# A change to a kernel

A Trainium2 kernel in raw Bass. Each change is traced through the code before it is run; then its result is given, and at the end why.

## The inputs

From the reference program:

~~~python
kernel_name = 'mk_early_fusion_embed_d2_tok_img768_r4_6aa579'
~~~

The reference program's inputs, by name, type and shape:

~~~text
x: float32 [4, 3, 64, 64]
x_txt: int32 [4, 77]
mask_BS_i0_1: int32 [4, 77]
L0_tok_W0: float32 [64, 48]
L0_tok_b0: float32 [64]
L0_tok_W1: float32 [64, 192]
L0_tok_b1: float32 [64]
L0_tok_W2: float32 [64, 768]
L0_tok_b2: float32 [64]
L0_tok_Wf: float32 [192, 192]
L0_tok_bf: float32 [192]
L0_tok_idx0: int32 [4096]
L0_tok_idx1: int32 [1024]
L0_tok_idx2: int32 [256]
L0_txt_word_emb: float32 [30522, 192]
L0_txt_pos_emb3: float32 [3, 192]
L0_txt_type_emb: float32 [2, 192]
L0_txt_emb_ln_g: float32 [192]
L0_txt_emb_ln_b: float32 [192]
L0_txt_Wq: float32 [2, 192, 192]
L0_txt_bq: float32 [2, 192]
L0_txt_Wk: float32 [2, 192, 192]
L0_txt_bk: float32 [2, 192]
L0_txt_Wv: float32 [2, 192, 192]
L0_txt_bv: float32 [2, 192]
L0_txt_Wo: float32 [2, 192, 192]
L0_txt_bo: float32 [2, 192]
L0_txt_ln1_g: float32 [2, 192]
L0_txt_ln1_b: float32 [2, 192]
L0_txt_W1: float32 [2, 192, 768]
L0_txt_b1: float32 [2, 768]
L0_txt_W2: float32 [2, 768, 192]
L0_txt_b2: float32 [2, 192]
L0_txt_ln2_g: float32 [2, 192]
L0_txt_ln2_b: float32 [2, 192]
L0_txt_Wg: float32 [192, 192]
L0_txt_bg: float32 [192]
L0_txt_pos_emb2: float32 [128, 192]
L0_txt_type_emb2: float32 [2, 192]
L0_txt_norm_g: float32 [192]
L0_txt_norm_b: float32 [192]
L0_attn_Wq: float32 [192, 192]
L0_attn_bq: float32 [192]
L0_attn_Wk: float32 [192, 192]
L0_attn_bk: float32 [192]
L0_attn_Wv: float32 [192, 192]
L0_attn_bv: float32 [192]
L0_attn_Wo: float32 [192, 192]
L0_attn_bo: float32 [192]
L0_ffn_gate_weight: float32 [16, 192]
L0_ffn_Wg: float32 [16, 768, 192]
L0_ffn_Wu: float32 [16, 768, 192]
L0_ffn_Wd: float32 [16, 192, 768]
L0_ffn_Ws_g: float32 [384, 192]
L0_ffn_Ws_u: float32 [384, 192]
L0_ffn_Ws_d: float32 [192, 384]
L1_attn_mu: float32 [12, 192]
L1_attn_val_w: float32 [192, 192]
L1_attn_val_b: float32 [192]
L1_attn_w1: float32 [192, 768]
L1_attn_b1: float32 [768]
L1_attn_w2: float32 [768, 192]
L1_attn_b2: float32 [192]
L1_attn_ln_g: float32 [192]
L1_attn_ln_b: float32 [192]
L1_ffn_Wg: float32 [192, 8]
L1_ffn_W1: float32 [8, 192, 768]
L1_ffn_b1: float32 [8, 768]
L1_ffn_W2: float32 [8, 768, 192]
L1_ffn_b2: float32 [8, 192]
~~~

## The kernel

This version passes the check below. Parts that the changes do not touch are left out, as marked.

~~~python
from contextlib import ExitStack, contextmanager
import concourse.bass as bass
from concourse import mybir
ALU = mybir.AluOpType
ACT = mybir.ActivationFunctionType
AX = mybir.AxisListType
F32 = mybir.dt.float32
I32 = mybir.dt.int32
U32 = mybir.dt.uint32
I8 = mybir.dt.int8
BF16 = mybir.dt.bfloat16
B = 4
IMG_TOK = 256
TXT_TOK = 77
SEQ = IMG_TOK + TXT_TOK
N = B * SEQ
D = 192
# ... lines 18 to 25 left out
DH = D // HEADS
# ... lines 27 to 44 left out
XD = 256
WG, WU, WB, WD = 0, FF, 2 * FF, 3 * FF
# ... lines 47 to 51 left out
SLOTB = 128
NSB = (N + E1 * (SLOTB - 1)) // SLOTB
# ... lines 54 to 65 left out
        sb = lambda n, s, d=F32: ctx.enter_context(nc.sbuf_tensor(n, s, d))
# ... lines 67 to 76 left out
    def k(self, name, rows=128):
        o, n = KC[name]
        return self.konst[0:rows, o:o + n]
# ... lines 80 to 90 left out
def signals(nc, stage, *names, soft=()):
    with ExitStack() as s:
        sems = [s.enter_context(nc.semaphore(f"{stage}_{n}")) for n in names]
        yield sems
        with nc.Block() as block:
            @block.gpsimd
            def _(pool):
                for run in runs([x.num for n, x in zip(names, sems) if n in soft]):
# ... lines 99 to 101 left out
def bc(ap, n, at):
    shape = list(ap.shape)
    return ap.unsqueeze(at).to_broadcast(shape[:at] + [n] + shape[at:])
def layer_norm(m, name, src, dst, nblk, blk, eps, gamma=None, beta=None, background=None,
# ... lines 106 to 111 left out
    with signals(nc, name, "mean", "centred", "squared", "var", "std", "recip", "spread", "normed", "affine",
                 "loaded") as (mean, centred, squared, var, std, recip, spread, normed, affine, loaded):
        with nc.Block() as block:
            if loads:
                @block.sync
                def _(sp):
                    for to, source in loads:
                        sp.dma_start(to, source).then_inc(loaded, 16)
# ... lines 120 to 179 left out
            def _(dve):
# ... lines 181 to 185 left out
                def norm(j):
# ... lines 187 to 190 left out
                    nc.vector.tensor_tensor(out, m.cen[:, :, cols], bc(ps[0:Q, BANKS + j % BANKS, 0:blk], C, 1),
                                            ALU.mult).then_inc(normed, 1)
# ... lines 193 to 212 left out
class Patches:
    GATHERS = 2 * 16 + 8 + 2
    def __init__(self, m, ctx, loaded, gathered):
        sb = lambda n, s, d=F32: ctx.enter_context(m.nc.sbuf_tensor(n, s, d))
# ... lines 217 to 224 left out
    def gather(self, pool, upto):
        pool.wait_ge(self.loaded, 16)
        for k in range(self.done, upto):
            src, dst = self.targets[k]
            pool.indirect_dma_start(dst, None, self.m.d[src],
                                    bass.IndirectOffsetOnAxis(ap=self.idx[:, k:k + 1], axis=0))\
                .then_inc(self.gathered, 16)
        self.done = upto
# ... lines 233 to 236 left out
        sb = lambda n, s, d=F32: ctx.enter_context(nc.sbuf_tensor(n, s, d))
# ... lines 238 to 354 left out
    before = SLOTS[:SLOTS.index((kind, i))]
# ... lines 356 to 358 left out
        sb = lambda n, s, d=F32: ctx.enter_context(m.nc.sbuf_tensor(n, s, d))
# ... lines 360 to 373 left out
        self.add = sb("txt_add", [Q + 1, 4, D])
# ... lines 375 to 390 left out
def text_stage(m, patches, xs, s_fill):
    nc, ps = m.nc, m.ps
    with ExitStack() as ctx:
# ... lines 394 to 399 left out
        with signals(nc, "txt", "ids", "const", "pos", "wa0", "vecs", "wm0", "wl1", "last", "rows0", "rows1", "rows2",
# ... lines 401 to 404 left out
                     soft=("rows0", "rows1", "rows2", "types")) as (
# ... lines 406 to 411 left out
            with nc.Block() as block:
                @block.sync
                def _(sp):
# ... lines 415 to 447 left out
                    for k in range(5):
                        sp.dma_start(fill[:, 19 * k:19 * (k + 1), :], bc(zeros[:, :], 19, 1)).then_inc(s_fill, 16)
                @block.gpsimd
                def _(pool):
# ... lines 452 to 455 left out
                    for g in range(WTILES):
                        for r in range(3):
                            pool.indirect_dma_start(v.e[:, g * 3 + r, :], None, m.d["word_emb"],
                                                    bass.IndirectOffsetOnAxis(ap=v.tri[:, r * 3 + g:r * 3 + g + 1],
                                                                              axis=0)).then_inc(s_rows[g], 16)
# ... lines 461 to 465 left out
                    for b in range(B):
                        pool.indirect_dma_start(v.aux[:, b, :], None, m.d["type2"],
                                                bass.IndirectOffsetOnAxis(ap=v.tt[:, b:b + 1], axis=0))\
# ... lines 469 to 472 left out
                    for r in (0, 2):
                        pool.tensor_tensor(v.keep[:, r, :], v.keep[:, r, :], v.keep[:, 1, :], ALU.mult)\
                            .then_inc(s_set, 1)
                    pool.wait_ge(s_ty, 16 * B)
                    pool.tensor_tensor(v.aux[:, :, :], v.aux[:, :, :], bc(v.pos2[:, :], B, 1), ALU.add)\
                        .then_inc(s_set, 1)
                    patches.gather(pool, Patches.GATHERS)
                    pool.wait_ge(s_set, 5)
                    for g in range(WTILES):
# ... lines 482 to 485 left out
                        for c in range(C):
                            pool.tensor_tensor(v.kept[:, c, :, :],
                                               x[0:Q, c, at(i):at(i) + GT].rearrange("p (r n) -> p r n", r=3),
                                               v.keep[:, :, g * WT:(g + 1) * WT], ALU.mult).then_inc(s_kept, 1)
# ... lines 490 to 637 left out
                def _(act):
                    def std(sem, k, kind, n, rows, done):
                        act.wait_ge(sem, k)
                        nc.scalar.activation(v.rs[0:rows, kind, 0:n], v.mv[0:rows, kind, 0:n, 1], ACT.Sqrt, bias=eps)\
# ... lines 642 to 724 left out
                def _(dve):
                    n = [0]
                    def link(ins):
                        n[0] += 1
                        ins.then_inc(s_v, 1)
                        dve.wait_ge(s_v, n[0])
                    def stats(kind, parts, done):
# ... lines 732 to 735 left out
                        for r in range(len(parts)):
                            ins = nc.vector.bn_aggr(v.mv[0:rows, kind, r, :], v.st[0:rows, r, :])
                        ins.then_inc(done, 1)
                    def norm(kind, parts, to, std, k, done):
                        rows = parts[0].shape[0]
                        rs = v.rs[0:rows, kind, 0:len(parts)]
                        dve.wait_ge(std, k)
                        link(nc.vector.reciprocal(rs, rs))
                        for r, part in enumerate(parts):
                            ins = nc.vector.tensor_scalar(to[r], part, v.mv[0:rows, kind, r, 0:1], rs[:, r:r + 1],
                                                          ALU.subtract, ALU.mult)
                        ins.then_inc(done, 1)
                    def scores(i):
# ... lines 749 to 752 left out
                        for q in range(3):
                            ins = nc.vector.tensor_tensor(v.prod[:, q, :, :], bc(v.qkv[:, g, q, 0:D], 3, 1),
                                                          v.qkv[:, g, :, D:2 * D], ALU.mult)
# ... lines 756 to 760 left out
                        for k in range(3):
                            ins = nc.vector.tensor_scalar(s[:, :, k, :], s[:, :, k, :], DH ** -0.5,
                                                          v.kbias[:, k * 3 + g:k * 3 + g + 1], ALU.mult, ALU.add)
                        link(ins)
                        link(nc.vector.tensor_reduce(v.red[:, :, :], s.rearrange("p q k h -> p q h k"), AX.X, ALU.max))
                        nc.vector.tensor_tensor(s, s, bc(v.red[:, :, :], 3, 2), ALU.subtract).then_inc(s_sc, 1)
                    def values(i):
# ... lines 768 to 772 left out
                        link(nc.vector.tensor_tensor(s, s, bc(v.red[:, :, :], 3, 2), ALU.mult))
                        for q in range(3):
                            ins = nc.vector.tensor_tensor(
                                v.prod[:, q, :, :].rearrange("p k (h d) -> p k h d", d=DH), bc(s[:, q, :, :], DH, 3),
                                v.qkv[:, g, :, 2 * D:3 * D].rearrange("p k (h d) -> p k h d", d=DH), ALU.mult)
# ... lines 778 to 787 left out
                    link(nc.vector.tensor_scalar(v.kbias[:, :], v.kbias[:, :], -1.0, 10000.0, ALU.add, ALU.mult))
                    nc.vector.memset(v.kbias[:, 3:6], 0.0)
                    dve.wait_ge(s_pos, 32)
                    link(nc.vector.tensor_tensor(v.pos3[:, :, :], v.pos3[:, :, :], bc(v.type0[:, :], 3, 1), ALU.add))
# ... lines 792 to 809 left out
                    for i in range(GL):
# ... lines 811 to 819 left out
                        if i >= 3:
# ... lines 821 to 825 left out
                            for c in range(C):
                                nc.vector.tensor_tensor(v.gx[:, :, c, 1 + g * WT:1 + (g + 1) * WT], v.kept[:, c, :, :],
                                                        m.cen[:, c, 0:GT].rearrange("p (r n) -> p r n", r=3), ALU.mult)\
# ... lines 829 to 836 left out
HQ = 4
# ... lines 838 to 841 left out
def attention0(m):
    nc, ps = m.nc, m.ps
    xq = m.cen
    with ExitStack() as ctx:
        sb = lambda n, s, d=F32: ctx.enter_context(nc.sbuf_tensor(n, s, d))
# ... lines 847 to 853 left out
        x8 = sb("a0_x8", [Q, C, N], I8)
# ... lines 855 to 896 left out
        with signals(nc, "a0", "max", "all", "scale", "set", "bo", "bias", "quant", "xq", "proj", "qk", "value", "ve",
# ... lines 898 to 909 left out
            with nc.Block() as block:
                @block.gpsimd
                def _(pool):
# ... lines 913 to 916 left out
                    pool.partition_all_reduce(scale[:, 0:1], scale[:, 1:2], Q, bass.bass_isa.ReduceOp.max)\
# ... lines 918 to 1065 left out
                def _(dve):
                    def quantise(b):
                        cols = slice(b * SEQ, (b + 1) * SEQ)
                        nc.vector.tensor_scalar(x8[:, :, cols], m.x[0:Q, :, cols], scale[:, 1:2], None, ALU.mult)\
                            .then_inc(s_q8, 1)
                        dve.wait_ge(s_q8, b + 1)
                        nc.vector.tensor_scalar(xq[:, :, cols], x8[:, :, cols], scale[:, 0:1], None, ALU.mult)\
# ... lines 1073 to 1079 left out
                    nc.vector.tensor_scalar(scale[:, 0:1], scale[:, 0:1], 1.0 / 127.0, 1e-8, ALU.mult, ALU.max)\
# ... lines 1081 to 1085 left out
                    for s in sorted(fill):
# ... lines 1087 to 1098 left out
                        for u in fill[s]:
# ... lines 1100 to 1104 left out
                            elif u[0] == "turn":
# ... lines 1106 to 1115 left out
                                to = cr[:, b % 2, :, ch * HQ * DH:(ch + 1) * HQ * DH]
                                nc.vector.tensor_tensor(to.rearrange("p t (h d) -> p t h d", d=DH), t4[:, :, :, 0:DH],
                                                        bc(rd[:, :, :], DH, 3), ALU.mult).then_inc(s_nm, 1)
# ... lines 1119 to 1126 left out
def pick_tokens(m, x_rows, y_rows, ids, vals, wgu, wd, gw, early_weights, zr):
    nc, ps = m.nc, m.ps
    with ExitStack() as ctx:
        sb = lambda n, s, d=F32: ctx.enter_context(nc.sbuf_tensor(n, s, d))
# ... lines 1131 to 1138 left out
        xr = sb("pk_xr", [RT, TILES, XD])
# ... lines 1140 to 1142 left out
        with signals(nc, "pk", "score", "sig", "turned", "rows", "zero", "stored", "gu", "silu", "up", "hid",
                     "down", "downc", "round", "order", "best", "topf") as (
                s_sc, s_sg, s_tn, s_r, s_z, s_st, s_gu, s_si, s_up, s_h, s_d, s_dc, s_v, s_o, s_b, s_tf):
            with nc.Block() as block:
# ... lines 1147 to 1215 left out
                def _(act):
# ... lines 1217 to 1225 left out
                    for t in range(TILES):
                        act.wait_ge(s_tn, t + 1)
                        nc.scalar.copy(xr[:, t, 0:D], ps[0:RT, 4 + t % 2, 0:D])
                        nc.scalar.copy(xr[:, t, D:XD], ps[0:RT, 4 + t % 2, 128:D]).then_inc(s_r, 1)
# ... lines 1230 to 1243 left out
                def _(pool):
                    pool.memset(zr[:, :, :], 0.0).then_inc(s_z, 1)
                    for u in range(NBLK * FSC):
# ... lines 1247 to 1251 left out
                        nc.gpsimd.tensor_tensor(g[:, j % 2, f, :], sg[:, u % 2, :], su[:, u % 2, :], ALU.mult)\
# ... lines 1253 to 1256 left out
                def _(dve):
                    n = [0]
                    def link(ins):
                        n[0] += 1
                        ins.then_inc(s_v, 1)
                        dve.wait_ge(s_v, n[0])
# ... lines 1263 to 1279 left out
                    for k, (_, _, at, to) in enumerate(PLACES):
                        r, slot = slice(at, to), min(k, 1)
# ... lines 1282 to 1285 left out
                        link(nc.vector.scalar_tensor_tensor(step[r, k, :], number2, float(HALF), number,
                                                            ALU.add, ALU.subtract))
                        link(nc.vector.tensor_tensor(step[r, k, :], step[r, k, :], less[r, k, :], ALU.mult))
                        if k < 2:
                            nc.vector.tensor_tensor(ids[r, k, :], step[r, k, :], number, ALU.add)
def run_experts(m, x_rows, y_rows, ids, vals, w, s_wu, s_wd, yr, s_yl):
# ... lines 1292 to 1294 left out
    with ExitStack() as ctx:
        sb = lambda n, s, d=F32: ctx.enter_context(nc.sbuf_tensor(n, s, d))
        xg = sb("ex_xg", [128, 4, 2, XD])
# ... lines 1298 to 1305 left out
        with signals(nc, "ex", "gath0", "gath1", "gath2", "gath3", "turned", "xt", "up", "silu", "hid", "main", "tail",
                     "out", "scat0", "scat1", soft=("gath0", "gath1", "gath2", "gath3", "scat0", "scat1")) as (
# ... lines 1308 to 1315 left out
            with nc.Block() as block:
# ... lines 1317 to 1328 left out
                def _(pool):
                    def gather(e):
                        if e >= 4:
                            pool.wait_ge(s_tn, e - 3)
                        for k, r in enumerate((first, tail)):
                            pool.indirect_dma_start(xg[r, e % 4, k, :], None, x_rows,
                                                    bass.IndirectOffsetOnAxis(ap=ids[r, k, e:e + 1], axis=0))\
                                .then_inc(s_g[e % 4], 16)
                    def scatter(e):
                        if e >= 2:
                            pool.wait_ge(s_sc[e % 2], 32 * (e // 2))
                        for k, r, src in ((0, first, yo[:, e % 4, :]), (1, tail, yt[rest(e), e // 2 % 2, :])):
                            pool.indirect_dma_start(y_rows[e % 2],
                                                    bass.IndirectOffsetOnAxis(ap=ids[r, k, e:e + 1], axis=0),
                                                    src, None, compute_op=ALU.add).then_inc(s_sc[e % 2], 16)
                    for e in range(4):
                        gather(e)
                    for e in range(0, E0, 2):
                        for n in (e + 4, e + 5):
                            if n < E0:
                                gather(n)
# ... lines 1350 to 1355 left out
                def _(pe):
                    def turn(e):
# ... lines 1358 to 1360 left out
                        for k, r in enumerate((first, tail)):
                            n, at = r.stop - r.start, k * 128
                            nc.tensor.transpose(ps[:, TURNED, at:at + n], xg[r, e % 4, k, 0:128], m.konst[r, r])
                            last = nc.tensor.transpose(ps[:, TURNED, CAP + at:CAP + at + n],
                                                       xg[r, e % 4, k, 128:XD], m.konst[r, r])
# ... lines 1366 to 1429 left out
                def _(dve):
# ... lines 1431 to 1436 left out
                    def product(e):
                        if e >= 3:
                            dve.wait_ge(s_dt, (e - 3) // 2 + 1)
                        for fc in range(2):
                            dve.wait_ge(s_si, 2 * e + fc + 1)
                            nc.vector.tensor_tensor(hid[:, e % 3, 3 * fc:3 * fc + 3, :], sg[:, fc, :, :],
                                                    ps[:, UP[2 + fc], 0:3 * CAP].rearrange("p (f n) -> p f n", f=3),
                                                    ALU.mult).then_inc(s_h, 1)
                    def out(e):
# ... lines 1446 to 1448 left out
                        nc.vector.tensor_scalar(yo[:, e % 4, :], ps[:, MAIN[e % 2], 0:D], vals[:, 0, e:e + 1],
                                                None, ALU.mult).then_inc(s_o, 1)
                    def out_tails(e):
                        dve.wait_ge(s_dt, (e + 1) // 2)
                        for x in (e - 1, e):
# ... lines 1454 to 1456 left out
                            nc.vector.tensor_scalar(yt[r, x // 2 % 2, :], ps[r, TAIL, 0:D], vals[r, 1, x:x + 1],
                                                    None, ALU.mult).then_inc(s_o, 1)
# ... lines 1459 to 1469 left out
def experts_pick(m, yr, s_yl):
    nc = m.nc
    x_rows = nc.dram_tensor("x_rows", (N, XD), F32, kind="Internal").ap()
    y_rows = [nc.dram_tensor(f"y_rows{i}", (N, D), F32, kind="Internal").ap() for i in range(2)]
# ... lines 1474 to 1494 left out
            run_experts(m, x_rows, y_rows, ids, vals, w, s_wu, s_wd, yr, s_yl)
SLOTROWS = 11 * SLOTB
XS_ROWS = (E1 - 1) * SLOTROWS + NSB * SLOTB
XE = XD + 4
EB2 = FF + FF // 2 + FC
EW1 = EB2 + D
EW2 = FC * D
WDEEP, XDEEP = 4, 6
ROUNDS = B + 3
GAMMAS = 2
def second_slots():
    at, order = {}, 0
    for i in range(ROUNDS):
        chain, late, last = i < B, 0 <= i - 1 < B, 0 <= i - 3 < B
        units = ([("rows", i, 2)] * chain + [("up", (i - 1, f + 3 * k), 1) for f in range(3) for k in range(2)] * late
                 + ([("dist", (i, t), 1) for t in range(ST)] + [("val", i, 2)]) * chain
                 + [("logit", i - 3, 1)] * last + ([("exps", i, 1), ("sum", i, 2)]) * chain
                 + [("rank", i - 3, 1)] * last)
        for kind, key, size in units:
            if order % 4 + size > 4:
                order += 4 - order % 4
            at[kind, key] = order
# ... lines 1517 to 1520 left out
class Second:
    def __init__(self, m, ctx, yr):
        sb = lambda n, s, d=F32: ctx.enter_context(m.nc.sbuf_tensor(n, s, d))
# ... lines 1524 to 1532 left out
        self.hh = sb("l1_hh", [RT, ST, XD])
# ... lines 1534 to 1557 left out
        self.cmp = sb("l1_cmp", [1, NSB, E1])
        self.own = sb("l1_own", [1, NSB])
        self.base = sb("l1_base", [1, NSB])
        self.wat = sb("l1_wat", [1, NSB], I32)
        self.rowat = sb("l1_rowat", [1, NSB], I32)
        self.w1at = sb("l1_w1at", [1, NSB], I32)
        self.zero = sb("l1_zero", [128, D])
        self.bw = sb("l1_bw", [128, WDEEP, EW1])
# ... lines 1566 to 1571 stand in the diff
        self.xc = m.sq[0:Q, :, 0:SEQ]
        self.bh = m.h_all[:, :, :].rearrange("p c n -> p (c n)")[:, 0:2 * FF].rearrange("p (u f n) -> p u f n", u=2, f=FC)
def second_layer(m, yr, s_yl, s_fill, xs, out):
    nc, ps = m.nc, m.ps
    with ExitStack() as ctx:
        v = Second(m, ctx, yr)
        we = ctx.enter_context(nc.sbuf_tensor("l1_we", [128, E1 * EW2], F32))
        seq = lambda b: slice(b * SEQ, (b + 1) * SEQ)
        tile = lambda b, t: slice(b * SEQ + t * RT, b * SEQ + (t + 1) * RT)
        bank = lambda kind, key: 4 + SECOND[kind, key] % 4
        pair = lambda b, w: ps[0:RT, b:b + 2, :].rearrange("p a f -> p (a f)")[:, 0:ST * 256]\
            .rearrange("p (t f) -> p t f", t=ST)[:, :, 0:w]
        spot = lambda b, t: (b + t // 2, t % 2 * 256)
        with signals(nc, "l1", "cw", "cm", "we", "once", "rows", "ysum", "hrows", "var1", "std1", "norm1", "turn1", "x", "mcopy", "mu", "max", "e12",
                     "dist", "p", "val", "ve", "exps", "ecopy", "sum", "mult", "hh", "res", "turn2", "y", "up", "gelu",
# ... lines 1587 to 1601 stand in the diff
                def _(sp):
                    sp.dma_start(v.wv[0:Q, :, :], m.d["a1_wv"][0:Q, :, :]).then_inc(s_cw, 16)
                    sp.dma_start(v.wv[Q:Q + 1, :, :], m.d["a1_wv"][Q:Q + 1, :, :]).then_inc(s_cw, 16)
                    sp.dma_start(v.w1[:, :], m.d["a1_w1"]).then_inc(s_cm, 16)
                    sp.dma_start(v.b1[:, :], m.d["a1_b1"]).then_inc(s_cm, 16)
                    sp.dma_start(v.w2[:, :, :], m.d["a1_w2"]).then_inc(s_cm, 16)
                    sp.dma_start(v.gb[:, :, :], m.d["a1_gb"].rearrange("o (k d) -> o k d", k=3)
                                 .to_broadcast([RT, 3, D])).then_inc(s_cm, 16)
                    sp.dma_start(v.wg[:, :, :], m.d["e1_gate"]).then_inc(s_cm, 16)
                    sp.wait_ge(s_on, 1)
                    sp.dma_start(out[N:N + 128, :], v.zero[:, :]).then_inc(s_ba, 16)
                    sp.wait_ge(s_hh, 1)
                    for e in range(E1):
                        sp.dma_start(we[:, e * EW2:(e + 1) * EW2], m.d["e1_w2"][e * 128:(e + 1) * 128, :])\
                            .then_inc(s_we, 16)
                    rows_out = out[0:N, :].rearrange("(t p) d -> p t d", p=RT)
                    for b in range(B):
                        sp.wait_ge(s_hn, b + 1)
                        sp.dma_start(rows_out[:, ST * b:ST * (b + 1), :], v.ht[:, ST * b:ST * (b + 1), :])\
                            .then_inc(s_ba, 16)
                    def load_weights(u):
                        if u >= WDEEP:
                            sp.wait_ge(s_by, u - WDEEP + 1)
                        own = sp.value_load(v.w1at[0:1, u:u + 1], min_val=0, max_val=(E1 - 1) * 128)
                        sp.dma_start(v.bw[:, u % WDEEP, :], m.d["e1_w1"][bass.ds(own, 128), :])\
                            .then_inc(s_bw[u % WDEEP], 16)
                    def load_rows(u):
                        if u >= XDEEP:
                            sp.wait_ge(s_by, u - XDEEP + 1)
                        rowat = sp.value_load(v.rowat[0:1, u:u + 1], min_val=0, max_val=XS_ROWS - SLOTB)
                        sp.dma_start(v.bx[:, u % XDEEP, :], xs[bass.ds(rowat, SLOTB), :]).then_inc(s_br[u % XDEEP], 16)
# ... lines 1633 to 1637 left out
                    for u in range(1, NSB):
# ... lines 1639 to 1641 left out
                        if u + 2 < NSB:
                            load_rows(u + 2)
                @block.gpsimd
                def _(pool):
                    rows = lambda b: slice(ST * b, ST * (b + 1))
                    pool.memset(v.zero[:, :], 0.0).then_inc(s_on, 1)
                    pool.memset(v.xr[:, :, XD:XE], 0.0).then_inc(s_on, 1)
                    pool.wait_ge(s_on, 2)
                    pool.tensor_copy(v.xr[:, :, XD + 1], m.k("tok", RT)).then_inc(s_on, 1)
                    for i in range(ROUNDS):
                        k, q = i - 2, i - 3
                        if i < B:
# ... lines 1654 to 1656 left out
                            pool.tensor_tensor(v.ht[:, rows(i), :], v.ht[:, rows(i), :], bc(v.gb[:, 1, :], ST, 1), ALU.add)\
                                .then_inc(s_hb, 1)
                        if 0 <= k < GAMMAS:
                            pool.wait_ge(s_n2, k + 1)
                            pool.tensor_tensor(v.n2[:, :, :], v.n2[:, :, :], bc(v.gb[:, 0, :], ST, 1), ALU.mult)\
# ... lines 1662 to 1666 left out
                        if i < B:
# ... lines 1668 to 1670 left out
                            pool.tensor_tensor(v.res[:, i % 2, :, :], v.hh[:, :, 0:D], bc(v.gb[:, 2, :], ST, 1), ALU.add)\
                                .then_inc(s_re, 1)
                        if 0 <= q < B:
                            if q == 0:
                                pool.wait_ge(s_fill, 80)
                                pool.wait_ge(s_on, 3)
                            pool.wait_ge(s_n3, q + 1)
                            pool.tensor_copy(v.xr[:, rows(q), D:XD], v.xr[:, rows(q), 128:D]).then_inc(s_tw, 1)
                            pool.wait_ge(s_tw, q + 1)
                            pool.wait_ge(s_sl, q + 1)
                            for t in range(ST * q, ST * (q + 1)):
                                pool.indirect_dma_start(xs, bass.IndirectOffsetOnAxis(ap=v.slots[:, t:t + 1], axis=0),
# ... lines 1683 to 1694 stand in the diff
                def _(pe):
                    held = {}
                    turned = []
                    def hold(kind, key, size, *freed):
                        at = SECOND[kind, key]
                        for a in range(at, at + size):
                            b = next((b for b in range(a - 4, -1, -4) if b in held), None)
                            for f in held[b] if b is not None else ():
# ... lines 1703 to 1726 left out
                            nc.tensor.matmul(ps[:, bank("up", (j, u)), 0:SEQ], v.w1[:, u * 128:(u + 1) * 128],
                                             v.xh[:, j % 2, 0, :], start=True, stop=False)
                        for k in range(2):
                            r = slice(64 * k, 64 * k + 64)
                            nc.tensor.matmul(ps[:, bank("up", (j, f + 3 * k)), 0:SEQ], v.w1[r, FF + f * 128:FF + (f + 1) * 128],
                                             v.xh[r, j % 2, 1, :], start=False, stop=True).then_inc(s_u, 1)
# ... lines 1733 to 1853 left out
                    def columns(u):
                        pe.wait_ge(s_br[u % XDEEP], 16 * (u // XDEEP + 1))
                        if u >= 2:
                            pe.wait_ge(s_bx, u - 1)
                        x, b = v.bx[:, u % XDEEP, :], 7 * (u % 2)
                        nc.tensor.transpose(ps[:, b, 0:SLOTB], x[:, 0:128], m.ident(SLOTB))
                        nc.tensor.transpose(ps[:, b, SLOTB:2 * SLOTB], x[:, 128:XD], m.ident(SLOTB)).then_inc(s_bt, 1)
                    def block_up(u):
# ... lines 1862 to 1864 left out
                        for fc in range(2):
                            if u >= 2:
                                pe.wait_ge(s_bs, 2 * (u - 2) + fc + 1)
                            for f in range(3):
                                at = (3 * fc + f) * 128
                                nc.tensor.matmul(ps[:, b + fc, f * SLOTB:(f + 1) * SLOTB], v.bw[:, u % WDEEP, at:at + 128],
                                                 v.bt[:, u % 2, 0, :], start=f == 0, stop=False, skip_group_check=True)
                        for f in range(3):
                            for fc in range(2):
                                r, at = slice(64 * fc, 64 * fc + 64), FF + f * 128
                                last = nc.tensor.matmul(ps[:, b + fc, f * SLOTB:(f + 1) * SLOTB],
                                                        v.bw[r, u % WDEEP, at:at + 128], v.bt[r, u % 2, 1, :],
                                                        start=False, stop=f == 2, skip_group_check=True)
                                if f == 2:
                                    last.then_inc(s_bu, 1)
                    def block_down(u):
                        wat = pe.value_load(v.wat[0:1, u:u + 1], min_val=0, max_val=(E1 - 1) * EW2)
                        if u >= 2:
                            pe.wait_ge(s_by, u - 1)
                        for f in range(FC):
                            if f % 3 == 0:
                                pe.wait_ge(s_bs, 2 * u + f // 3 + 1)
                            last = nc.tensor.matmul(ps[:, BD + u % 2, 0:D], v.bh[:, u % 2, f, :],
                                                    we[:, bass.ds(wat + f * D, D)], start=f == 0, stop=f == FC - 1)
                        last.then_inc(s_bd, 1)
# ... lines 1890 to 1894 left out
                    for u in range(NSB):
                        if u + 1 < NSB:
                            block_up(u + 1)
                        if u + 2 < NSB:
# ... lines 1899 to 1901 left out
                def _(act):
                    def std(sem, n, kind, eps, done):
                        act.wait_ge(sem, n)
                        nc.scalar.activation(v.rs[:, kind, :], v.mv[:, kind, :, 1], ACT.Sqrt, bias=eps).then_inc(done, 1)
# ... lines 1906 to 1973 left out
                    for u in range(NSB):
                        for fc in range(2):
                            act.wait_ge(s_bu, 2 * u + fc + 1)
                            if u >= 2 and fc == 0:
                                act.wait_ge(s_bd, u - 1)
                            for f in range(3 * fc, 3 * fc + 3):
                                at = FF + FF // 2 + f
                                last = nc.scalar.activation(v.bh[:, u % 2, f, :],
                                                            ps[:, 1 + 2 * (u % 2) + fc, f % 3 * SLOTB:(f % 3 + 1) * SLOTB],
                                                            ACT.Silu, bias=v.bw[:, u % WDEEP, at:at + 1])
                            last.then_inc(s_bs, 1)
                @block.vector
                def _(dve):
                    n = [0]
                    def link(ins):
                        n[0] += 1
                        ins.then_inc(s_lk, 1)
                        dve.wait_ge(s_lk, n[0])
                    def stats(kind, parts, done):
                        for t, part in enumerate(parts):
                            ins = nc.vector.bn_stats(v.st[:, kind, t, :], part)
                        link(ins)
                        for t in range(ST):
                            ins = nc.vector.bn_aggr(v.mv[:, kind, t, :], v.st[:, kind, t, :])
                        ins.then_inc(done, 1)
                    def norm(kind, parts, to, std, k, done):
                        dve.wait_ge(std, k)
                        link(nc.vector.reciprocal(v.rs[:, kind, :], v.rs[:, kind, :]))
                        for t, part in enumerate(parts):
                            ins = nc.vector.tensor_scalar(to[t], part, v.mv[:, kind, t, 0:1], v.rs[:, kind, t:t + 1],
                                                          ALU.subtract, ALU.mult)
# ... lines 2005 to 2016 left out
                    for i in range(ROUNDS):
                        j, k, q = i - 1, i - 2, i - 3
                        chain, late, end = i < B, 0 <= j < B, 0 <= q < B
                        if chain:
# ... lines 2021 to 2024 left out
                            for at, to in two:
                                dve.wait_ge(s_h, 2 * i + to - 1)
                                part = v.ht[:, ST * i + at:ST * i + to, :]
                                nc.vector.tensor_tensor(part, part, pair(bank("rows", i), D)[:, at:to, :], ALU.add)\
# ... lines 2029 to 2037 left out
                            link(nc.vector.tensor_tensor(v.kc[:, 1, :], var, rs, ALU.mult))
                            link(nc.vector.scalar_tensor_tensor(v.kc[:, 0, :], v.kc[:, 1, :], -1.0, rs, ALU.mult, ALU.mult))
                            nc.vector.tensor_scalar(xn4[:, :, 0, Q], v.kc[:, 0, :], D / 2.0, None, ALU.mult)
                            for t in range(ST):
                                ins = nc.vector.tensor_scalar(xn4[:, t, :, 0:Q], halves(rows[t]), v.mv[:, 0, t, 0:1],
                                                              rs[:, t:t + 1], ALU.subtract, ALU.mult)
# ... lines 2044 to 2046 left out
                        if GAMMAS <= k < B:
                            mine = v.ht[:, ST * k:ST * (k + 1), :]
                            dve.wait_ge(s_n2, k + 1)
                            link(nc.vector.tensor_tensor(v.n2[:, :, :], v.n2[:, :, :], bc(v.gb[:, 0, :], ST, 1), ALU.mult))
                            dve.wait_ge(s_hb, k + 1)
                            nc.vector.tensor_tensor(mine, mine, v.n2[:, :, :], ALU.add).then_inc(s_hn, 1)
                        if chain:
# ... lines 2054 to 2059 left out
                            nc.vector.tensor_scalar(v.nmx[:, 0:1], v.nmx[:, 0:1], -2.0 / D, None, ALU.mult).then_inc(s_mx, 1)
# ... lines 2061 to 2063 left out
                        if end:
# ... lines 2065 to 2071 left out
                            nc.vector.tensor_tensor(v.sh[:, :, :], lg, bc(v.red[:, :], E1, 2), ALU.subtract).then_inc(s_sh, 1)
                        if chain:
                            dve.wait_ge(s_v, i + 1)
                            dve.wait_ge(s_ec, i + 1)
                            nc.vector.tensor_tensor(v.ve[:, :, 0:D].rearrange("p t (h d) -> p t h d", d=DH),
                                                    pair(bank("val", i), D).rearrange("p t (h d) -> p t h d", d=DH),
                                                    bc(v.ve[:, :, D:D + HEADS], DH, 3), ALU.mult).then_inc(s_ve, 1)
                        if end:
# ... lines 2080 to 2082 left out
                            link(nc.vector.tensor_scalar(v.lt[:, :, :], v.sh[:, :, :], 0.0, -float(E1), ALU.is_equal, ALU.mult))
                            link(nc.vector.tensor_tensor(v.lt[:, :, :], v.lt[:, :, :], iota, ALU.add))
                            link(nc.vector.tensor_reduce(v.red[:, :], v.lt[:, :, :], AX.X, ALU.min))
                            link(nc.vector.tensor_tensor(v.one[:, tiles, :], v.lt[:, :, :], bc(v.red[:, :], E1, 2),
# ... lines 2087 to 2093 left out
                            nc.vector.reciprocal(v.xr[:, tiles, XD], v.red[:, :]).then_inc(s_oh, 1)
                        if chain:
# ... lines 2096 to 2104 left out
                            nc.vector.tensor_tensor(hh.rearrange("p t (h d) -> p t h d", d=DH),
                                                    sums[:, :, 0:D].rearrange("p t (h d) -> p t h d", d=DH),
                                                    bc(v.rd[:, :, :], DH, 3), ALU.mult).then_inc(s_nm, 1)
                            dve.wait_ge(s_nm, i + 1)
                            link(nc.vector.tensor_tensor(v.hh[:, :, D:XD], v.hh[:, :, 128:D], xn4[:, :, 1, 128 - Q:Q], ALU.add))
# ... lines 2110 to 2115 left out
                        if end:
                            dve.wait_ge(s_r, q + 1)
                            rank = ps[0:RT, bank("rank", q), 0:ST * E1].rearrange("p (t e) -> p t e", t=ST)
                            base = m.k("base8", RT).rearrange("p (t e) -> p t e", t=ST)
                            link(nc.vector.tensor_tensor(v.lt[:, :, :], rank, base, ALU.add))
                            link(nc.vector.tensor_tensor(v.lt[:, :, :], v.lt[:, :, :], v.one[:, tiles, :], ALU.mult))
                            link(nc.vector.tensor_reduce(v.red[:, :], v.lt[:, :, :], AX.X, ALU.add))
                            nc.vector.tensor_copy(v.slots[:, tiles], v.red[:, :]).then_inc(s_sl, 1)
                        if late:
# ... lines 2125 to 2128 left out
                            for at, to in two:
                                nc.vector.tensor_tensor(v.n2[:, at:to, :], v.res[:, j % 2, at:to, :],
                                                        ps[0:RT, 0:2, :].rearrange("p a f -> p (a f)")[:, 0:ST * 256]
                                                        .rearrange("p (t f) -> p t f", t=ST)[:, at:to, 0:D], ALU.add)\
# ... lines 2133 to 2138 left out
                    link(nc.vector.tensor_scalar(v.cnt[:, :], ps[0:RT, bank("count", 0), 0:E1], float(SLOTB - 1), None,
# ... lines 2140 to 2147 left out
                    first = bc(v.first[0:1, 0:E1], NSB, 1)
# ... lines 2149 to 2151 left out
                    link(nc.vector.tensor_tensor(v.cmp[:, :, :], v.cmp[:, :, :], first, ALU.mult))
                    link(nc.vector.tensor_reduce(v.base[:, :], v.cmp[:, :, :], AX.X, ALU.max))
                    link(nc.vector.tensor_tensor(v.base[:, :], blk[:, :, 0], v.base[:, :], ALU.subtract))
                    link(nc.vector.tensor_scalar(v.base[:, :], v.base[:, :], float(SLOTB), None, ALU.mult))
                    link(nc.vector.scalar_tensor_tensor(v.base[:, :], v.own[:, :], float(SLOTROWS), v.base[:, :],
                                                        ALU.mult, ALU.add))
                    link(nc.vector.tensor_copy(v.rowat[:, :], v.base[:, :]))
                    link(nc.vector.tensor_scalar(v.w1at[:, :], v.own[:, :], 128.0, None, ALU.mult))
                    nc.vector.tensor_scalar(v.wat[:, :], v.own[:, :], float(EW2), None, ALU.mult).then_inc(s_at, 1)
                    def columns(u):
                        tok = v.bx[:, u % XDEEP, XD + 1:XD + 2]
                        dve.wait_ge(s_bt, u + 1)
                        if u >= 2:
                            dve.wait_ge(s_bu, 2 * (u - 1))
                        if u >= XDEEP:
                            dve.wait_ge(s_bst[(u - XDEEP) % 4], 16 * ((u - XDEEP) // 4 + 1))
                        nc.vector.tensor_copy(v.bt[:, u % 2, :, :], ps[:, 7 * (u % 2), 0:C * SLOTB]
# ... lines 2169 to 2184 stand in the diff
                        if u + 2 < NSB:
                            columns(u + 2)
                        rows_done(u)
def program(nc, dram, out):
    with ExitStack() as ctx:
        m = Machine(nc, ctx, dram)
        xs = nc.dram_tensor("slot_x", (XS_ROWS, XE), F32, kind="Internal").ap()
        with signals(nc, "ahead", "filled", *[f"rows{b}" for b in range(B)]) as (s_fill, *s_yl):
            with signals(nc, "patches", "loaded", "gathered", soft=("gathered",)) as (loaded, gathered):
# ... lines 2194 to 2216 left out
def constants():
# ... lines 2218 to 2226 left out
    put("tok", (np.arange(TILES) * RT + np.arange(RT)[:, None] - N).astype(np.float32))
    put("row", np.arange(128, dtype=np.float32).reshape(128, 1))
    put("blk", np.tile(np.repeat(np.arange(NSB, dtype=np.float32), E1), (128, 1)))
# ... lines 2230 to 2322 left out
    a["e1_w1"] = np.concatenate([w1[:, :128], tails, b1, b2], 2).reshape(E1 * 128, EW1)
    a["e1_w2"] = i["L1_ffn_W2"].reshape(E1, FC, 128, D).transpose(0, 2, 1, 3).reshape(E1 * 128, EW2)
    return {k: ac(x) for k, x in a.items()}
def kernel(**inputs):
    import numpy as np
    import concourse.bacc as bacc
    from concourse.bass_utils import run_bass_kernel_spmd as run
    arrays = layout({k: np.asarray(v) for k, v in inputs.items()})
    nc = bacc.Bacc("TRN2", target_bir_lowering=False, num_devices=1)
    dram = {k: nc.dram_tensor(f"in_{k}", v.shape, mybir.dt.from_np(v.dtype), kind="ExternalInput").ap()
            for k, v in arrays.items()}
    out = nc.dram_tensor("out", (N + 128, D), F32, kind="ExternalOutput").ap()
    program(nc, dram, out)
    r = run(nc, [{f"in_{k}": v for k, v in arrays.items()}], core_ids=[0])
    return r.results[0]["out"][:N].reshape(B, SEQ, D)
~~~

## The check

Each version is built for the chip and then run in the instruction-level simulator with its race detector on. The run must end, and the outputs must be finite and agree with the reference within bounds. A version can fail by a data race, a semaphore race, a deadlock, NaN or inf, wrong values, a read of memory that it has not written, or a refusal by the build. The simulator fills memory that was never written with NaN and refuses most reads of bytes that still belong to an earlier tile.

## Change 1, to the kernel above

~~~diff
--- before.py
+++ after.py
@@ -1566,6 +1566,7 @@
         self.bx = sb("l1_bx", [128, XDEEP, XE])
         self.bt = sb("l1_bt", [128, 2, C, SLOTB])
         self.by = sb("l1_by", [128, 4, D])
+        self.bh1 = sb("l1_bh", [128, 4, D])
         self.odd = sb("l1_odd", [128, 2])
         self.to = sb("l1_to", [128, XDEEP], I32)
         self.hid = m.cen_all[:, :, :].rearrange("p c n -> p (c n)")[:, 0:FC * SEQ].rearrange("p (f n) -> p f n", f=FC)
@@ -1587,15 +1588,18 @@
                      "down", "dsum", "var2", "std2", "norm2", "beta", "gamma", "h", "var3", "std3", "norm3", "turn3", "xc",
                      "logit", "shift", "ex", "onehot", "rank", "slots", "placed", "count", "where", "link",
                      "brow0", "brow1", "brow2", "brow3", "brow4", "brow5", "bw0", "bw1", "bw2", "bw3", "bturn", "bx",
-                     "bup", "bsilu", "bdown", "bout", "twice", "base", "badd0", "badd1", "badd2", "badd3",
-                     soft=("placed", "badd0", "badd1", "badd2", "badd3")) as (
+                     "bup", "bsilu", "bdown", "bout", "twice", "base", "bput0", "bput1", "bput2", "bput3",
+                     "token", "own0", "own1", "own2", "own3",
+                     soft=("placed", "bput0", "bput1", "bput2", "bput3", "own0", "own1", "own2", "own3")) as (
                 s_cw, s_cm, s_we, s_on, s_h, s_ya, s_hc, s_var1, s_std1, s_n1, s_x, s_xf, s_mc, s_mu, s_mx, s_e,
                 s_d, s_p, s_v, s_ve, s_et, s_ec, s_nu, s_nm, s_hh, s_re, s_y, s_yf, s_u, s_g,
                 s_w, s_ds, s_var2, s_std2, s_n2, s_hb, s_gm, s_hn, s_var3, s_std3, s_n3, s_z, s_zf,
                 s_l, s_sh, s_ex, s_oh, s_r, s_sl, s_pl, s_cnt, s_at, s_lk,
                 s_b0, s_b1, s_b2, s_b3, s_b4, s_b5, s_bw0, s_bw1, s_bw2, s_bw3, s_bt, s_bx,
-                s_bu, s_bs, s_bd, s_by, s_tw, s_ba, s_bst0, s_bst1, s_bst2, s_bst3):
+                s_bu, s_bs, s_bd, s_by, s_tw, s_ba, s_bst0, s_bst1, s_bst2, s_bst3,
+                s_to, s_bg0, s_bg1, s_bg2, s_bg3):
             s_bst = (s_bst0, s_bst1, s_bst2, s_bst3)
+            s_bg = (s_bg0, s_bg1, s_bg2, s_bg3)
             s_br, s_bw = (s_b0, s_b1, s_b2, s_b3, s_b4, s_b5), (s_bw0, s_bw1, s_bw2, s_bw3)
             with nc.Block() as block:
                 @block.sync
@@ -1683,12 +1687,21 @@
                                                         v.xr[:, t, :], None).then_inc(s_pl, 16)
                     pool.wait_ge(s_pl, 16 * TILES)
                     pool.wait_ge(s_ba, 16 * (B + 1))
+                    def gather(u):
+                        pool.wait_ge(s_to, u + 1)
+                        if u >= 4:
+                            pool.wait_ge(s_by, u - 3)
+                        pool.indirect_dma_start(v.bh1[:, u % 4, :], None, out,
+                                                bass.IndirectOffsetOnAxis(ap=v.to[:, u % XDEEP:u % XDEEP + 1], axis=0))\
+                            .then_inc(s_bg[u % 4], 16)
+                    gather(0)
+                    gather(1)
                     for u in range(NSB):
+                        if u + 2 < NSB:
+                            gather(u + 2)
                         pool.wait_ge(s_by, u + 1)
-                        if u:
-                            pool.wait_ge(s_bst[(u - 1) % 4], 16 * ((u - 1) // 4 + 1))
                         pool.indirect_dma_start(out, bass.IndirectOffsetOnAxis(ap=v.to[:, u % XDEEP:u % XDEEP + 1], axis=0),
-                                                v.by[:, u % 4, :], None, compute_op=ALU.add).then_inc(s_bst[u % 4], 16)
+                                                v.by[:, u % 4, :], None).then_inc(s_bst[u % 4], 16)
                     for u in range(NSB - 4, NSB):
                         pool.wait_ge(s_bst[u % 4], 16 * (u // 4 + 1))
                 @block.tensor
@@ -2169,16 +2182,18 @@
                                               .rearrange("p (c n) -> p c n", c=C)).then_inc(s_bx, 1)
                         link(nc.vector.tensor_scalar(v.odd[:, u % 2:u % 2 + 1], tok, 0.0, None, ALU.is_equal))
                         link(nc.vector.tensor_tensor(v.odd[:, u % 2:u % 2 + 1], v.odd[:, u % 2:u % 2 + 1], m.k("row"), ALU.mult))
-                        link(nc.vector.scalar_tensor_tensor(v.to[:, u % XDEEP:u % XDEEP + 1], tok, float(N),
-                                                            v.odd[:, u % 2:u % 2 + 1], ALU.add, ALU.add))
+                        nc.vector.scalar_tensor_tensor(v.to[:, u % XDEEP:u % XDEEP + 1], tok, float(N),
+                                                       v.odd[:, u % 2:u % 2 + 1], ALU.add, ALU.add).then_inc(s_to, 1)
+                        dve.wait_ge(s_to, u + 1)
                     def rows_done(u):
                         dve.wait_ge(s_bd, u + 1)
                         if u >= 4:
                             dve.wait_ge(s_bst[u % 4], 16 * (u // 4))
                         link(nc.vector.tensor_tensor(v.by[:, u % 4, :], ps[:, 5 + u % 2, 0:D],
                                                      v.bw[:, u % WDEEP, EB2:EW1], ALU.add))
-                        nc.vector.tensor_scalar(v.by[:, u % 4, :], v.by[:, u % 4, :], v.bx[:, u % XDEEP, XD:XD + 1], None,
-                                                ALU.mult).then_inc(s_by, 1)
+                        dve.wait_ge(s_bg[u % 4], 16 * (u // 4 + 1))
+                        nc.vector.scalar_tensor_tensor(v.by[:, u % 4, :], v.by[:, u % 4, :], v.bx[:, u % XDEEP, XD:XD + 1],
+                                                       v.bh1[:, u % 4, :], ALU.mult, ALU.add).then_inc(s_by, 1)
                     columns(0)
                     columns(1)
                     for u in range(NSB):
~~~

### Trace

1. The diff, hunk by hunk.
 - Allocation: `self.bh1 = sb("l1_bh", [128, 4, D])`, 4 × 192 × 4 = 3072 bytes per partition.
 - Semaphores: `badd0..3` become `bput0..3`, still bound to `s_bst0..3`. `token` and `own0..3` are added, bound to `s_to` and `s_bg0..3`. `s_bg` is the tuple.
 - Pool queue: a new `gather(u)` reads rows of `out` into `v.bh1[:, u % 4, :]`. The wait on scatter u-1 goes. The scatter loses `compute_op=ALU.add`.
 - Vector: the last instruction of `columns(u)` now increments `s_to`. `rows_done(u)` waits on `s_bg[u % 4]` and adds `v.bh1` by `scalar_tensor_tensor`.

2. Names and space. Five names are added at the end of the list and five variables at the end of the tuple, in the same order. The four renamed ones keep their place, and the soft list holds the new names. The attribute `bh1` does not collide with `self.bh`, which is a view of `m.h_all` and has no name of its own. Growth is 3 KiB. The total of the stage cannot be formed, since lines 1524 to 1557 are mostly left out.

3. Operands. In `scalar_tensor_tensor(v.by, v.by, v.bx[..XD:XD+1], v.bh1, ALU.mult, ALU.add)` every operand is SBUF F32 and starts at partition 0. The two tensor inputs are [128, 192] and the scalar is [128, 1], so the quadrants agree. The value is by × gate + old row. The old version computed by × gate and let the DMA add it. For a real row the arithmetic is equal.

4. Does the program run to its end? Pool issues gather(0) after `s_to` ≥ 1, gather(1) after 2 and, at u = 0, gather(2) after 3. Vector runs columns(0), columns(1), then at u = 0 columns(2), which supplies the third increment, then rows_done(0). That waits `s_bg[0]` ≥ 16, from gather(0), already issued. Middle trip u = 7: gather(9) waits `s_to` ≥ 10, given by columns(9), the first thing Vector does at u = 7. It also waits `s_by` ≥ 6, given by rows_done(5). columns(9) waits `s_bst[3]` ≥ 16, which is scatter 3, issued earlier. rows_done(7) waits `s_bst[3]` ≥ 16 × 1, and `s_bg[3]` ≥ 32 from gather(7), issued at u = 5. At the last two trips no gather is issued and only `s_by` is awaited. There is no cycle.

5. Can one semaphore be met by two DMAs in flight? `s_bg[0]`: gather(4) waits `s_by` ≥ 1, so rows_done(0) has already waited gather(0) to 16. `s_bst[0]`: scatter 4 follows `s_by` ≥ 5, and rows_done(4) first waited `s_bst[0]` ≥ 16. One transfer per slot in each case, so no semaphore mixing.

6. SBUF reuse. `bh1` slot u % 4 is refilled only after `s_by` ≥ u - 3, so the reader rows_done(u-4) is over. `v.to` slot u % 6 is rewritten in columns(u) after scatter u-6 has completed. That scatter follows rows_done(u-6), which waited gather(u-6), so both readers of the index are over. The link replaced by `s_to` is followed by `dve.wait_ge(s_to, u + 1)`, so Vector's own order after the write of `v.to` is kept. `v.by` slot u % 4 keeps its wait on scatter u-4.

7. Is `out` written before it is gathered? `pool.wait_ge(s_ba, 16 * (B + 1))` covers the four `rows_out` stores and the zero store to `out[N:N + 128]`. Both precede gather(0), so the first reads see written bytes.

8. Which rows does block u touch? `tok` is column XD+1. For a real token it is index - N, from `constants`, so it is never 0 and `to` = index. For a filler slot the row of `xs` is zero, `is_equal` gives 1, `odd` becomes the partition p, and `to` = N + p. Rows inside one DMA are distinct. Each token is placed once by `v.slots[:, t:t + 1]`, so real rows of different blocks are disjoint. Filler rows are not: every block whose partition p is filler names `out[N + p]`.

9. Do several blocks have filler at the same p? N = 4 × 333 = 1332. NSB covers the worst case, `(N + E1 * (SLOTB - 1)) // SLOTB`. E1 is left out. `base8` suggests 8, which gives 2348 // 128 = 18 blocks = 2304 slots for 1332 tokens, hence 972 filler rows over 18 blocks. Partition 127 is filler in the last block of every expert whose count is not a multiple of 128. At an average of 166 tokens that is about every second block, and blocks past the used ones should be all filler (the lines that place them are partly left out). Overlap within a few neighbouring blocks is therefore practically certain.

10. What orders scatter u-1 and scatter u now? The removed lines were `if u: pool.wait_ge(s_bst[(u - 1) % 4], ...)`. What remains is `pool.wait_ge(s_by, u + 1)`. rows_done(u) waits scatter u-4, and columns(u+2), ahead of it in Vector's order, also waits scatter u-4. So scatters u-2 and u-1 may both be in flight when scatter u is issued. Take 16 and 17 if both are filler: scatter 17 does not require scatter 16 complete, and both write `out[1332 + p]` for all p. The Trainium skill's page "DMA: Bandwidth & Descriptors" says that two DMAs through the same engine are not ordered, and that only the completion semaphore orders them. Pool queue order does not close this.

11. The new read against the writes. At trip u, gather(u+2) is issued just before scatter u, and its completion is awaited only by rows_done(u+2). Scatter u therefore runs beside gather(u+1) and gather(u+2). At u = 1, gather(3) reads `out` while scatter 0 may be landing and scatter 1 comes next. If blocks 1 and 3 both end an expert, `out[N + 127]` is read by one and written by the other with no semaphore between. Gather(u+2) also has scatters u-1, u-2 and u-3 possibly open before it. This is a read/write conflict in DRAM beside the write/write one of step 10.

12. Do these show in values? Filler rows hold zero gate times something finite, plus an old value, and `[:N]` drops them. The result would stay right, so only the ordering is at fault. The unordered scatters into `xs` in the passing code reach disjoint slots, so they do not show that overlapping rows are tolerated.

13. Weighing. Waits, slots, operands and real-token values hold. What remains is the shared filler region `out[N:N + 128]`, which unserialised scatters write and early gathers read. The forecast is a data race in DRAM, met in the first trips whose blocks share a filler partition. The doubt is whether the detector follows the register-indexed rows of `out`. A space refusal is a smaller possibility.

Verdict before the run: it fails with a data race (chance of passing: 21 in 100).

### Result

The version failed with a data race.

~~~text
RaceCondition: Single-core race (core 0)
WRITE(out) without proper synchronization with prior op WRITE(out) that updates l1_bput1 to 16, but this WRITE only waited on l1_bput1 >= 0 since its last clear or decrement (8 increments before that are not counted). Both are SDMA packets (numbered per (queue, engine) ring, over the whole run, in the order their producers registered them): prior is packet #136 on SWDGE queue 0 (qPoolDynamic) engine 4; current is packet #140 on SWDGE queue 0 (qPoolDynamic) engine 4: same ring (engine 4), but no packet from #136 up to (not including) #140 carries DMB or WB, and a bit on the later packet itself  [cut]
Prior Instruction I-6413 :  PL DMACopy out=[dt.float32@out_set:[[192, 1460], [1, 192]]] in=[dt.float32@l1_by_set+192:[[768, 128], [1, 192]], dt.int32@l1_to_set+1:[[6, 128], [1, 1]], R[Pool_last_index_6411]] queue=qPoolDynamic mode=Copy oob_is_err=True cce_op=AluOpType.bypass single_packet=False ant_dge_precooked=False  update:S[l1_bput1]+=16
Current Instruction I-6431 :  PL DMACopy out=[dt.float32@out_set:[[192, 1460], [1, 192]]] in=[dt.float32@l1_by_set+576:[[768, 128], [1, 192]], dt.int32@l1_to_set+3:[[6, 128], [1, 1]], R[Pool_last_index_6429]] queue=qPoolDynamic mode=Copy oob_is_err=True cce_op=AluOpType.bypass single_packet=False ant_dge_precooked=False  update:S[l1_bput3]+=16
~~~

## Trying a fix

Step 10 found this: the prior write on `l1_bput1` (`l1_to` column 1) is scatter 1, the current one on `l1_bput3` (column 3) scatter 3. Packets #136 and #140 share engine 4, unordered; the message is cut there. Step 11's gathers need the same cure.

~~~diff
--- before.py
+++ after.py
@@ -1695,7 +1695,10 @@
                                                 bass.IndirectOffsetOnAxis(ap=v.to[:, u % XDEEP:u % XDEEP + 1], axis=0))\
                             .then_inc(s_bg[u % 4], 16)
+                        pool.wait_ge(s_bg[u % 4], 16 * (u // 4 + 1))
                     gather(0)
                     gather(1)
                     for u in range(NSB):
+                        if u:
+                            pool.wait_ge(s_bst[(u - 1) % 4], 16 * ((u - 1) // 4 + 1))
                         if u + 2 < NSB:
                             gather(u + 2)
~~~

Each trip now awaits scatter u-1 before gather(u+2) and scatter u, and every gather lands before Pool continues, so shared filler rows have one access open at a time. Both waits name transfers already issued, so no cycle forms. Gathers, the Vector addition and plain scatters stay. The remaining risk is a fault that the first race hid, perhaps in counts; the recounted slots and semaphores make that unlikely. Chance of passing: 88 in 100.

The patched version passed the check.

The pass confirms that the two waits together remove the race; the patched version was not run on a chip. The patch cures the fault, but orders more than needed: gather(1) waits for gather(0), though both only read. It gives up the overlap of scatters with each other and of gathers with scatters, and restores the wait that the change removed. Neither wait was run alone.

## Why change 1 failed

The rule that decides is step 10's, from the Trainium skill's page "DMA: Bandwidth & Descriptors": sharing a queue or engine does not order two DMA writes of the same bytes, and a completion wait does. Within one ring a write does follow an earlier read, but not an earlier write. The first kernel's wait on `s_bst[(u - 1) % 4]` supplied that order, and there each accumulate began only after the one before had landed.

On a chip the order is equally open (not run), but the shared rows are dropped by `[:N]` and feed no real row. Only the checker objects.

The trace in hindsight. The forecast was right. Steps 8 and 10 decided it and hold: shared filler rows, and `s_by` leaving scatters u-2 and u-1 open. Step 11 also holds: gather(u+2) waits `s_to` ≥ u + 3, and `columns(u+2)` waits scatter u-4 before it gives that count, so scatters u-3 to u-1 may be open. Its example, gather(3) and then scatter 1, is a read before a write, which is in order wherever both use one ring. No run reported that second conflict. Step 9 guessed E1 = 8 from `base8`, and steps 8 and 12 took zero filler from partly left-out lines. Step 13's "register-indexed" is inexact: the row indices lie in SBUF, in `v.to`. The message prints no row; by step 8 only filler rows are shared, so the race shows that the detector reaches them, and the run itself, built with `l1_bh`, settles the doubt about space.

To carry over. When a wait between DMAs that write one tensor is removed, list every destination row that two of them can share, padding rows included, and check that a completion wait still separates each such pair. Do the same for a newly added gather and each write issued before it; a write issued after the gather is in order without a wait only where both use one ring.
